# A change to a kernel

A Trainium2 kernel in Tile for eight cores. Each change is traced through the code before it is run; then its result is given, and at the end why.

## The inputs

From the reference program:

~~~python
kernel_name = 'mk_recurrent_d1_jaxref_r8_b316b1'
~~~

The reference program's inputs, by name, type and shape, before any split over the cores:

~~~text
L0_attn_u: bfloat16 [4, 256, 256]
L0_attn_W_in: bfloat16 [1156, 256]
L0_attn_W_conv: bfloat16 [640, 1, 4]
L0_attn_b_conv: bfloat16 [640]
L0_attn_dt_bias: bfloat16 [4]
L0_attn_A_log: bfloat16 [4]
L0_attn_D: bfloat16 [4]
L0_attn_norm_w: bfloat16 [512]
L0_attn_W_out: bfloat16 [256, 512]
L0_ffn_wg: bfloat16 [256, 8]
L0_ffn_fc1_w: bfloat16 [8, 256, 1024]
L0_ffn_fc1_b: bfloat16 [8, 1024]
L0_ffn_fc2_w: bfloat16 [8, 1024, 256]
L0_ffn_fc2_b: bfloat16 [8, 256]
~~~

## The kernel

This version passes the check below. Parts that the changes do not touch are left out, as marked.

~~~python
import numpy as np
import ml_dtypes
import concourse.bass as bass
import concourse.tile as tile
from concourse import mybir
BF = mybir.dt.bfloat16
F32 = mybir.dt.float32
ACT = mybir.ActivationFunctionType
ALU = mybir.AluOpType
AX = mybir.AxisListType
ET = mybir.EngineType
GROUPS = [list(range(8))]
def input_shard_spec():
    e8 = ("core_a", "core_b", "hbm")
    return {
        "L0_ffn_fc1_w": (e8, None, None),
        "L0_ffn_fc1_b": (e8, None),
        "L0_ffn_fc2_w": (e8, None, None),
        "L0_ffn_fc2_b": (e8, None),
        "L0_attn_dt_bias": ("hbm",),
        "L0_attn_A_log": ("hbm",),
        "L0_attn_D": ("hbm",),
        "L0_attn_norm_w": ("hbm",),
        "L0_attn_W_out": (None, "hbm"),
    }
def kernel(tc, ins, outs):
    nc = tc.nc
    u = ins["L0_attn_u"][:].flatten_outer_dims()
    w_in, w_conv, b_conv = ins["L0_attn_W_in"], ins["L0_attn_W_conv"], ins["L0_attn_b_conv"]
    out = outs[0]
    pt_d = nc.inline_tensor(np.eye(8, dtype=np.float32), name="ptab")
    V, S, G, T = nc.vector, nc.scalar, nc.gpsimd, nc.tensor
    with tc.sbuf_pool(name="sb", bufs=1) as sb, tc.psum_pool(name="ps", bufs=1) as ps:
        def pst(tag, name, shape=(128, 512), dtype=F32):
            return ps.tile(list(shape), dtype, name=name, tag=tag, bufs={"t": 2, "l": 1, "g": 2, "m": 3}[tag])
        def sbt(name, shape, dtype=BF):
# ... lines 37 to 43 stand in the diff
        winz = sbt("winz", [128, 2, 256])
        wdt = sbt("wdt", [2, 256])
        wcv = sbt("wcv", [128, 5, 4])
        fc1 = sbt("fc1", [128, 2, 1024])
        fc2 = sbt("fc2", [128, 8, 256])
        wout = sbt("wout", [128, 2, 256])
        nwr = sbt("nwr", [2, 128])
        dpar = sbt("dpar", [128, 2])
        alog = sbt("alog", [128, 2])
        dtb = sbt("dtb", [128, 2])
        b1 = sbt("b1", [128, 8])
        b2 = sbt("b2", [1, 256])
        bcv = sbt("bcv", [1, 640])
        ident = sbt("ident", [128, 128])
        ustr = sbt("ustr", [128, 128])
        lstr = sbt("lstr", [128, 128])
        n256 = sbt("n256", [128, 128])
        maskn = sbt("maskn", [128, 384])
        iota = sbt("iota", [128, 256])
        uif = sbt("uif", [128, 128], F32)
        onesf = sbt("onesf", [128, 128], F32)
        zero = sbt("zero", [128, 512])
        ones = sbt("ones", [128, 256])
        mean_w = sbt("mean_w", [128, 128])
        epst = sbt("epst", [128, 1], F32)
        onet = sbt("onet", [128, 1], F32)
        mhalf = sbt("mhalf", [128, 1], F32)
        c01 = sbt("c01", [128, 2], F32)
# ... lines 72 to 78 stand in the diff
        ssend = sbt("ssend", [128, 260])
        srecv = sbt("srecv", [128, 8, 260])
        full = sbt("full", [128, 8, 256])
        def bc128(ap):
            return ap[:].unsqueeze(0).to_broadcast([128, 2])
        with tc.manual_schedule(engines={ET.SP}):
# ... lines 85 to 102 stand in the diff
            sy(out=xo[:], in_=u[bass.ds(pid * 128, 128), :])
        ENG = {ET.PE, ET.Activation, ET.DVE, ET.Pool}
        with tc.manual_schedule(engines=ENG):
            S.preload_act_table_set("natural_log_exp_and_others")
            S.dma_start(out=wg[:], in_=ins["L0_ffn_wg"][:, :].rearrange("(k p) e -> p k e", p=128))
# ... lines 108 to 114 stand in the diff
            V.memset(ones[:], 1.0)
            V.memset(onesf[:], 1.0)
            V.memset(epst[:], 1e-5)
            V.memset(onet[:], 1.0)
            V.memset(mhalf[:], -0.5)
            V.memset(c01[:, 0:1], 0.0)
            V.memset(c01[:, 1:2], 1.0)
# ... lines 122 to 223 stand in the diff
            wdr = sbt("wdr", [128, 2, 2], F32)
            wds = sbt("wds", [128, 2, 2, 2])
            wdmS = sbt("wdmS", [128, 2], F32)
            S.copy(out=wdmS[:], in_=wdm[:])
            G.tensor_tensor(out=wdr[:], in0=wdT[:], in1=wdmS[:].unsqueeze(1).to_broadcast([128, 2, 2]), op=ALU.subtract)
# ... lines 229 to 293 stand in the diff
            for k in range(2):
# ... lines 295 to 319 stand in the diff
                G.tensor_tensor(out=diag[:, t0 * 4:t1 * 4], in0=ident[:].unsqueeze(1).to_broadcast([128, n, 128]),
# ... lines 321 to 347 stand in the diff
                    for k in range(2):
                        T.matmul(xp[:, i, :], winT[:, k, 256 + t * 128:384 + t * 128], xmT[:, k, :], start=(k == 0), stop=(k == 1))
                V.tensor_copy(out=xpre[:, ts[0]:ts[0] + len(ts), 4:260], in_=xp[:, 0:len(ts), :])
            xc = sbt("xc", [128, 2, 256])
            bc = sbt("bc", [64, 2, 256])
            th = sbt("th", [128, 4, 256])
            def conv_bc():
                bcp = pst("m", "bcp", (64, 2, 256))
                for i in range(2):
                    for k in range(4):
                        T.matmul(bcp[:, i, :], diag[:, 8 + k, i * 64:(i + 1) * 64], xpre[:, 2, 1 + k:257 + k], start=(k == 0), stop=False)
                    T.matmul(bcp[:, i, :], bcx[:, 256 + i * 64:320 + i * 64], onerow, start=False, stop=True)
                S.activation(out=th[0:64, 2:4, :], in_=bcp[:], func=ACT.Tanh, scale=0.5)
                V.scalar_tensor_tensor(out=bc[:], in0=th[0:64, 2:4, :], scalar=1.0, in1=bcp[:], op0=ALU.add, op1=ALU.mult)
            def conv_x():
                cp = pst("m", "cp", (128, 2, 256))
                for t in range(2):
                    for k in range(4):
                        T.matmul(cp[:, t, :], diag[:, t * 4 + k, :], xpre[:, t, 1 + k:257 + k], start=(k == 0), stop=False)
                    T.matmul(cp[:, t, :], bcx[:, t * 128:(t + 1) * 128], onerow, start=False, stop=True)
                S.activation(out=th[:, 0:2, :], in_=cp[:], func=ACT.Tanh, scale=0.5)
                V.scalar_tensor_tensor(out=xc[:], in0=th[:, 0:2, :], scalar=1.0, in1=cp[:], op0=ALU.add, op1=ALU.mult)
            hT = sbt("hT", [128, 8, 256])
            def ffn1(mm):
                hp = pst("g", f"hp{mm}", (128, 2, 256))
                for i in range(2):
                    m = mm * 2 + i
                    for k in range(2):
                        T.matmul(hp[:, i, :], fc1[:, k, m:1024:8], dT[:, k, :], start=(k == 0), stop=(k == 1))
                for i in range(2):
                    m = mm * 2 + i
# ... lines 379 to 384 stand in the diff
            T.matmul(cc_p[:, 0, :], uif[:], adt[:, 0, :], start=True, stop=True)
            T.matmul(cc_p[:, 1, :], uif[:], adt[:, 1, :], start=True, stop=False)
            T.matmul(cc_p[:, 1, :], onesf[:], adt[:, 0, :], start=False, stop=True)
            cown = sbt("cown", [128, 2, 2], F32)
            csb = sbt("csb", [128, 2, 3, 2])
            cr1 = sbt("cr1", [128, 2, 2], F32)
            bias = sbt("bias", [128, 2, 2], F32)
            V.tensor_copy(out=cown[:], in_=cc_p[:])
            G.tensor_copy(out=csb[:, :, 0, :], in_=cown[:])
            G.tensor_tensor(out=cr1[:], in0=cown[:], in1=csb[:, :, 0, :], op=ALU.subtract)
# ... lines 395 to 412 stand in the diff
            z8 = sbt("z8", [128, 8], F32)
            V.tensor_reduce(out=z8[:], in_=ex[:, :, 0:8], axis=AX.X, op=ALU.add)
# ... lines 415 to 456 stand in the diff
                    j = jj * 2 + i
                    for c in range(2):
                        T.matmul(yp[:, i, :], PT[:, c, j * 128:(j + 1) * 128], eo[:, c, :], start=(c == 0), stop=(c == 1))
                if jj % 2 == 0:
# ... lines 461 to 466 stand in the diff
            cc.wait_inc(recv, n, acquire=[yrecv[:]])
        with tc.manual_schedule(engines=ENG):
            zs = sbt("zs", [128, 2, 256])
            zt = sbt("zt", [128, 2, 256])
            wzp = pst("t", "wzp", (128, 2, 256), BF)
            for k in range(2):
                for t in range(2):
                    T.transpose(wzp[:, k, t * 128:(t + 1) * 128], winz[:, t, k * 128:(k + 1) * 128], ident[:])
            V.tensor_copy(out=winT[:, :, 0:256], in_=wzp[:])
            zp = pst("m", "zp", (128, 2, 256))
            for t in range(2):
                for k in range(2):
                    T.matmul(zp[:, t, :], winT[:, k, t * 128:(t + 1) * 128], xmT[:, k, :], start=(k == 0), stop=(k == 1))
            S.activation(out=zt[:], in_=zp[:], func=ACT.Tanh, scale=0.5)
            V.scalar_tensor_tensor(out=zs[:], in0=zt[:], scalar=1.0, in1=zp[:], op0=ALU.add, op1=ALU.mult)
            g_p = pst("m", "g_p", (128, 384))
            T.matmul(g_p[:, 0:256], bc[:, 0, 0:128], bc[:, 1, :], start=True, stop=True)
            T.matmul(g_p[:, 256:384], bc[:, 0, 128:256], bc[:, 1, 128:256], start=True, stop=True)
            Gm = sbt("Gm", [128, 384])
            V.tensor_scalar(out=Gm[:], in0=g_p[:], scalar1=0.125, scalar2=None, op0=ALU.mult)
            xkp = pst("t", "xkp", (128, 4, 128), BF)
            for j in range(2):
                for h in range(2):
                    T.transpose(xkp[:, j * 2 + h, :], xc[:, h, j * 128:(j + 1) * 128], ident[:])
            xtk = sbt("xtk", [128, 4, 128])
            V.tensor_tensor(out=xtk[:], in0=xkp[:], in1=dt[:].unsqueeze(2).to_broadcast([128, 4, 128]), op=ALU.mult)
            MT = sbt("MT", [128, 2, 384])
            V.tensor_tensor(out=MT[:], in0=E[:], in1=Gm[:].unsqueeze(1).to_broadcast([128, 2, 384]), op=ALU.mult)
            y_p = pst("m", "y_p", (128, 2, 256))
            for h in range(2):
                T.matmul(y_p[:, h, :], dI[:, h, :], xc[:, h, :], start=True, stop=False)
                T.matmul(y_p[:, h, :], xtk[:, h, :], MT[:, h, 0:256], start=False, stop=False)
                T.matmul(y_p[:, h, 128:256], xtk[:, 2 + h, :], MT[:, h, 256:384], start=False, stop=True)
            gT = sbt("gT", [128, 2, 256])
            V.tensor_tensor(out=gT[:], in0=y_p[:], in1=zs[:], op=ALU.mult)
            gsq = sbt("gsq", [128, 2, 256])
            V.tensor_tensor(out=gsq[:], in0=gT[:], in1=gT[:], op=ALU.mult)
            nw_p = pst("t", "nw_p", (128, 2), BF)
            T.transpose(nw_p[:], nwr[:], ident[0:2, 0:2])
            nwc = sbt("nwc", [128, 2], F32)
            V.tensor_copy(out=nwc[:], in_=nw_p[:])
            wop = pst("t", "wop", (128, 2, 256), BF)
            for c in range(2):
                for t in range(2):
                    T.transpose(wop[:, c, t * 128:(t + 1) * 128], wout[:, t, c * 128:(c + 1) * 128], ident[:])
            woT = sbt("woT", [128, 2, 256])
            V.tensor_tensor(out=woT[:], in0=wop[:], in1=nwc[:].unsqueeze(2).to_broadcast([128, 2, 256]), op=ALU.mult)
            ms_p = pst("l", "ms_p", (128, 2))
            s_p = pst("m", "s_p", (128, 2, 256))
            for j in range(2):
                for c in range(2):
                    T.matmul(ms_p[:, j:j + 1], gsq[:, c, j * 128:(j + 1) * 128], ones[:, 0:1], start=(c == 0), stop=(c == 1))
                for c in range(2):
                    T.matmul(s_p[:, j, :], gT[:, c, j * 128:(j + 1) * 128], woT[:, c, :], start=(c == 0), stop=(c == 1))
            S.copy(out=ssend[:, 0:256], in_=s_p[:, bass.ds(1 - apar, 1), :].rearrange("p a f -> p (a f)"))
            moth = sbt("moth", [128, 1], F32)
            S.copy(out=moth[:], in_=ms_p[:, bass.ds(1 - apar, 1)])
            V.tensor_copy(out=ssend[:, 256:257], in_=moth[:])
            V.tensor_tensor(out=ssend[:, 257:258], in0=moth[:], in1=ssend[:, 256:257], op=ALU.subtract)
            smine = sbt("smine", [128, 256], F32)
            mmine = sbt("mmine", [128, 1], F32)
            S.copy(out=smine[:], in_=s_p[:, bass.ds(apar, 1), :].rearrange("p a f -> p (a f)"))
            S.copy(out=mmine[:], in_=ms_p[:, bass.ds(apar, 1)])
            V.memset(ssend[:, 258:260], 0.0)
        with tc.collective(replica_groups=GROUPS, shared_outs=[srecv[:]], sems=1, stream="c") as cc:
            (recv,) = cc.sems
            n = cc.remote_dma_broadcast_einops(srecv[:], ssend[:], remote_sem=recv, repeat="R p f -> S p R f")
            cc.wait_inc(recv, n, acquire=[srecv[:]])
        with tc.manual_schedule(engines=ENG):
            peer = (apid // 2) * 2 + (1 - apar)
            sth = sbt("sth", [128, 260], F32)
            S.copy(out=sth[:], in_=srecv[:, bass.ds(peer, 1), :].rearrange("p a f -> p (a f)"))
            msv = sbt("msv", [128, 1], F32)
            V.tensor_scalar(out=msv[:], in0=sth[:, 256:257], scalar1=mmine[:], scalar2=sth[:, 257:258], op0=ALU.add, op1=ALU.add)
            V.tensor_scalar(out=msv[:], in0=msv[:], scalar1=1.0 / 512.0, scalar2=4e-5, op0=ALU.mult, op1=ALU.add)
            rrs = sbt("rrs", [128, 1], F32)
            G.tensor_tensor(out=rrs[:], in0=msv[:], in1=mhalf[:], op=ALU.pow)
            s_sb = sbt("s_sb", [128, 256], F32)
            V.tensor_tensor(out=s_sb[:], in0=smine[:], in1=sth[:, 0:256], op=ALU.add)
            V.tensor_scalar(out=s_sb[:], in0=s_sb[:], scalar1=rrs[:], scalar2=0.5, op0=ALU.mult, op1=ALU.mult)
            fy = pst("g", "fy", (128, 256))
            for r in range(8):
                T.matmul(fy[:], ident[:], yrecv[:, r, :], start=(r == 0), stop=(r == 7))
            ft = sbt("ft", [128, 256], F32)
            S.activation(out=ft[:], in_=fy[:], func=ACT.Tanh, scale=0.5)
            pr = sbt("pr", [128, 256], F32)
            V.scalar_tensor_tensor(out=pr[:], in0=ft[:], scalar=1.0, in1=fy[:], op0=ALU.add, op1=ALU.mult)
            V.tensor_tensor(out=pr[:], in0=pr[:], in1=s_sb[:], op=ALU.mult)
            fin = sbt("fin", [128, 256])
            V.tensor_tensor(out=fin[:], in0=pr[:], in1=xo[:], op=ALU.add)
# ... lines 557 to 561 left out
~~~

## The check

Each version is built for the chip and then run in the instruction-level simulator with its race detector on. The run must end, and the outputs must be finite and agree with the reference within bounds. A version can fail by a data race, a semaphore race, a deadlock, NaN or inf, wrong values, a read of memory that it has not written, or a refusal by the build. The simulator fills memory that was never written with NaN and refuses most reads of bytes that still belong to an earlier tile. Tile gives a tile its slot at its first write; tiles of one tag take their slots in the order in which the code first writes them, while other ready work may be reordered; a deadlock over slots is found when the kernel is built.

## Change 1, to the kernel above

~~~diff
--- before.py
+++ after.py
@@ -37,7 +37,6 @@
             return sb.tile(list(shape), dtype, name=name)
         x = sbt("x", [128, 8, 256])
         ptab = sbt("ptabt", [128, 8], F32)
-        xm = sbt("xm", [128, 2, 256])
         xo = sbt("xo", [128, 256])
         wg = sbt("wg", [128, 2, 8])
         winx = sbt("winx", [128, 3, 256])
@@ -72,7 +71,7 @@
         mkp = sbt("mkp", [128, 17])
         xpre = sbt("xpre", [128, 3, 260])
         onerow = ones[0:1, :]
-        xr = u.rearrange("(p n) d -> p n d", n=8)
+        xr = u.rearrange("(n p) d -> p n d", p=128)
         sy = nc.sync.dma_start
         ysend = sbt("ysend", [128, 8, 256])
         yrecv = sbt("yrecv", [128, 8, 256])
@@ -85,18 +84,18 @@
             for q in range(4):
                 sy(out=x[:, 2 * q:2 * q + 2, :], in_=xr[:, 2 * q:2 * q + 2, :])
             sy(out=winx[:, 2, :], in_=w_in[1024:1152, :])
+            sy(out=wcv[:], in_=w_conv[:, 0, :].rearrange("(t p) k -> p t k", p=128))
             pid = nc.sync.partition_id()
             par = pid % 2
             sy(out=winx[:, 0:2, :], in_=w_in[bass.ds(par * 256 + 512, 256), :].rearrange("(t p) d -> p t d", p=128))
-            sy(out=wcv[:], in_=w_conv[:, 0, :].rearrange("(t p) k -> p t k", p=128))
             sy(out=alog[:], in_=bc128(ins["L0_attn_A_log"]))
             sy(out=dtb[:], in_=bc128(ins["L0_attn_dt_bias"]))
             sy(out=fc1[:], in_=ins["L0_ffn_fc1_w"][0].rearrange("(k p) h -> p k h", p=128))
             sy(out=b1[:], in_=ins["L0_ffn_fc1_b"][0].rearrange("(p m) -> p m", m=8))
             sy(out=bcv[:], in_=b_conv[:].unsqueeze(0))
-            sy(out=winz[:], in_=w_in[bass.ds(par * 256, 256), :].rearrange("(t p) d -> p t d", p=128))
             sy(out=b2[:], in_=ins["L0_ffn_fc2_b"][:, :])
             sy(out=fc2[:], in_=ins["L0_ffn_fc2_w"][0].rearrange("(p m) d -> p m d", m=8))
+            sy(out=winz[:], in_=w_in[bass.ds(par * 256, 256), :].rearrange("(t p) d -> p t d", p=128))
             sy(out=dpar[:], in_=bc128(ins["L0_attn_D"]))
             sy(out=nwr[:], in_=ins["L0_attn_norm_w"][:].rearrange("(c p) -> c p", p=128))
             sy(out=wout[:], in_=ins["L0_attn_W_out"][:, :].rearrange("(t p) c -> p t c", p=128))
@@ -108,7 +107,6 @@
             apid = nc.scalar.partition_id()
             apar = apid % 2
             S.dma_start(out=ptab[:], in_=pt_d[bass.ds(apid, 1), :].to_broadcast([128, 8]))
-            S.dma_start(out=xm[:], in_=u[bass.ds((apid // 2) * 256, 256), :].rearrange("(j p) d -> p j d", p=128))
             S.dma_start(out=wdt[:], in_=w_in[bass.ds(apar * 2 + 1152, 2), :])
             V.memset(zero[:], 0.0)
             V.memset(mean_w[:], 1.0 / 256.0)
@@ -122,102 +120,123 @@
             V.memset(mkp[:, 0:1], 0.0)
             V.memset(xpre[:, :, 0:4], 0.0)
             V.memset(maskn[:, 128:256], 0.0)
+            wgs = sbt("wgs", [128, 2, 3, 10])
+            V.memset(wgs[:, :, 0, 9:10], 1.0)
+            V.memset(wgs[:, :, 1:3, 9:10], 0.0)
+            vpid = nc.vector.partition_id()
+            vb = vpid // 2
+            ppid = nc.tensor.partition_id()
+            pb = ppid // 2
             def tri(out_, in_, step, cm, op, fill, n=128):
                 G.affine_select(out=out_, in_=in_, pattern=[[step, n]], compare_op=op, fill=fill, base=0, channel_multiplier=cm)
             tri(ident[:], ones[:, 0:128], -1, 1, ALU.is_equal, 0.0)
             G.iota(iota[:], pattern=[[1, 256]], base=-256, channel_multiplier=0, allow_small_or_imprecise_dtypes=True)
             tri(ustr[:], ones[:, 0:128], 1, -1, ALU.is_gt, 0.0)
             tri(lstr[:], ones[:, 0:128], -1, 1, ALU.is_gt, 0.0)
+            G.tensor_scalar(out=n256[:], in0=ident[:], scalar1=-256.0, scalar2=None, op0=ALU.mult)
+            tri(uif[:], onesf[:], 1, -1, ALU.is_ge, 0.0)
+            t2 = sbt("t2", [6, 2])
+            G.tensor_tensor(out=t2[:], in0=ident[0:6, 0:2], in1=ident[0:6, 2:4], op=ALU.add)
+            G.tensor_tensor(out=t2[:], in0=t2[:], in1=ident[0:6, 4:6], op=ALU.add)
+            sel = sbt("sel", [6, 2, 128])
+            G.tensor_copy(out=sel[:], in_=t2[:].unsqueeze(2).to_broadcast([6, 2, 128]))
+            G.tensor_scalar(out=maskn[:, 0:128], in0=lstr[:], scalar1=-1e30, scalar2=None, op0=ALU.mult)
+            G.tensor_scalar(out=maskn[:, 256:384], in0=lstr[:], scalar1=-1e30, scalar2=None, op0=ALU.mult)
             dz = pst("m", "dz")
             def dummy(n, w=512):
                 for _ in range(n):
                     T.matmul(dz[:, 0:w], zero[:, 0:128], zero[:, 0:w], start=True, stop=True)
             dummy(3)
+            st = sbt("st", [128, 8, 6], F32)
+            xT = sbt("xT", [128, 2, 1024])
+            lg_sb = sbt("lgs", [128, 8, 10], F32)
+            def x_t(q, e):
+                tp = pst("t", f"xtp{q}", (128, 2, 256), BF)
+                for k in range(2):
+                    for jj in range(2):
+                        T.transpose(tp[:, k, jj * 128:(jj + 1) * 128], x[:, 2 * q + jj, k * 128:(k + 1) * 128], ident[:])
+                if e is S:
+                    S.copy(out=xT[:, :, q * 256:(q + 1) * 256], in_=tp[:])
+                else:
+                    V.tensor_copy(out=xT[:, :, q * 256:(q + 1) * 256], in_=tp[:])
+            def stats(j):
+                V.bn_stats(out=st[:, j, :], in_=x[:, j, :])
+            x_t(0, S)
             wmp = pst("l", "wmp", (128, 8))
             for k in range(2):
                 T.matmul(wmp[:], mean_w[:], wg[:, k, :], start=(k == 0), stop=(k == 1))
-            wgs = sbt("wgs", [128, 2, 3, 9])
             r0 = sbt("r0", [128, 2, 8], F32)
+            wgo = sbt("wgo", [128, 2, 3, 8], F32)
+            stats(0)
             V.tensor_tensor(out=r0[:], in0=wg[:], in1=wmp[:].unsqueeze(1).to_broadcast([128, 2, 8]), op=ALU.subtract)
-            G.tensor_copy(out=wgs[:, :, 0, 0:8], in_=r0[:])
-            G.tensor_tensor(out=r0[:], in0=r0[:], in1=wgs[:, :, 0, 0:8], op=ALU.subtract)
-            G.tensor_copy(out=wgs[:, :, 1, 0:8], in_=r0[:])
-            G.tensor_tensor(out=wgs[:, :, 2, 0:8], in0=r0[:], in1=wgs[:, :, 1, 0:8], op=ALU.subtract)
-            wgo = sbt("wgo", [128, 2, 3, 8], F32)
-            G.tensor_tensor(out=wgo[:], in0=wgs[:, :, :, 0:8],
+            x_t(1, V)
+            V.tensor_copy(out=wgs[:, :, 0, 0:8], in_=r0[:])
+            V.tensor_tensor(out=r0[:], in0=r0[:], in1=wgs[:, :, 0, 0:8], op=ALU.subtract)
+            x_t(2, S)
+            V.tensor_copy(out=wgs[:, :, 1, 0:8], in_=r0[:])
+            V.tensor_tensor(out=wgs[:, :, 2, 0:8], in0=r0[:], in1=wgs[:, :, 1, 0:8], op=ALU.subtract)
+            V.tensor_tensor(out=wgo[:], in0=wgs[:, :, :, 0:8],
                             in1=ptab[:].unsqueeze(1).unsqueeze(1).to_broadcast([128, 2, 3, 8]), op=ALU.mult)
-            st = sbt("st", [128, 10, 6], F32)
-            xT = sbt("xT", [128, 2, 1024])
-            lg = pst("l", "lg", (128, 8, 27))
-            lg_sb = sbt("lgs", [128, 8, 9], F32)
+            stats(1)
+            with nc.allow_low_precision("one-hot sum is exact"):
+                V.tensor_reduce(out=wgs[:, :, :, 8:9], in_=wgo[:], axis=AX.X, op=ALU.add)
+            x_t(3, S)
+            lg = pst("l", "lg", (128, 8, 30))
             def logits(q):
                 for j in (2 * q, 2 * q + 1):
                     for k in range(2):
                         T.matmul(lg[:, j, :], xT[:, k, j * 128:(j + 1) * 128], wgs[:, k].rearrange("p t e -> p (t e)"),
                                  start=(k == 0), stop=(k == 1))
+            stats(2)
+            stats(3)
+            ss = sbt("ss", [128, 4], F32)
+            sj = sbt("sj", [128, 256])
+            for j in range(4, 8):
+                S.activation(out=sj[:], in_=x[:, j, :], func=ACT.Square, accum_out=ss[:, j - 4:j - 3])
             for q in range(4):
-                tp = pst("t", f"xtp{q}", (128, 2, 256), BF)
-                for k in range(2):
-                    for jj in range(2):
-                        T.transpose(tp[:, k, jj * 128:(jj + 1) * 128], x[:, 2 * q + jj, k * 128:(k + 1) * 128], ident[:])
-                S.copy(out=xT[:, :, q * 256:(q + 1) * 256], in_=tp[:])
-                if q < 3:
-                    for jj in range(2):
-                        V.bn_stats(out=st[:, 2 * q + jj, :], in_=x[:, 2 * q + jj, :])
-                if q == 2:
-                    with nc.allow_low_precision("one-hot sum is exact"):
-                        V.tensor_reduce(out=wgs[:, :, :, 8:9], in_=wgo[:], axis=AX.X, op=ALU.add)
-                dummy(1)
-                if q == 3:
-                    for qq in range(3):
-                        logits(qq)
-            logits(3)
+                logits(q)
+            dummy(3)
             V.tensor_reduce(out=lg_sb[:], in_=lg[:].rearrange("p n (t e) -> p n e t", t=3), axis=AX.X, op=ALU.add)
-            V.bn_stats(out=st[:, 6, :], in_=x[:, 6, :])
             gt = sbt("gt", [128, 8, 8])
             V.tensor_tensor(out=gt[:], in0=lg_sb[:, :, 0:8], in1=lg_sb[:, :, 8:9].to_broadcast([128, 8, 8]), op=ALU.is_gt)
-            V.bn_stats(out=st[:, 7, :], in_=x[:, 7, :])
-            mu = sbt("mu", [128, 10, 1], F32)
-            df = sbt("df", [128, 10, 1], F32)
-            m2 = sbt("m2", [128, 10, 1], F32)
-            rs = sbt("rs", [128, 10], F32)
-            nmr = sbt("nmr", [128, 10], F32)
-            lv = sbt("lv", [128, 10], F32)
+            smv = lg_sb[:, 4:8, 9:10]
+            V.tensor_scalar(out=st[:, 4:8, 1:2], in0=smv, scalar1=1.0 / 256.0, scalar2=None, op0=ALU.mult)
+            mu = sbt("mu", [128, 8, 1], F32)
+            df = sbt("df", [128, 8, 1], F32)
+            m2 = sbt("m2", [128, 8, 1], F32)
+            rs = sbt("rs", [128, 8], F32)
+            nmr = sbt("nmr", [128, 8], F32)
+            lv = sbt("lv", [128, 8], F32)
             rank = sbt("rank", [128, 8], F32)
             V.tensor_reduce(out=rank[:], in_=gt[:], axis=AX.X, op=ALU.add)
-            V.bn_stats(out=st[:, 8, :], in_=xm[:, 0, :])
+            V.tensor_scalar(out=st[:, 4:8, 4:5], in0=smv, scalar1=1.0 / 256.0, scalar2=None, op0=ALU.mult)
             mk = mkp[:, 1:17]
             V.tensor_tensor(out=mk.rearrange("p (s n) -> p s n", s=2), in0=rank[:].unsqueeze(1).to_broadcast([128, 2, 8]),
                             in1=c01[:].unsqueeze(2).to_broadcast([128, 2, 8]), op=ALU.is_equal)
+            sm2 = sbt("sm2", [128, 4], F32)
+            V.scalar_tensor_tensor(out=sm2[:], in0=smv[:, :, 0], scalar=-1.0 / 256.0, in1=smv[:, :, 0], op0=ALU.mult, op1=ALU.mult)
             sc = sbt("sc", [128, 17])
             V.tensor_tensor_scan(out=sc[:], data0=ones[:, 0:17], data1=mkp[:], initial=0.0, op0=ALU.mult, op1=ALU.add)
-            V.bn_stats(out=st[:, 9, :], in_=xm[:, 1, :])
-            G.tensor_scalar(out=n256[:], in0=ident[:], scalar1=-256.0, scalar2=None, op0=ALU.mult)
             pos = pst("l", "pos", (128, 2, 8))
             T.matmul(pos[:], n256[:], mk, start=True, stop=False)
-            T.matmul(pos[:], ident[:], sc[:, 0:16], start=False, stop=False)
-            T.matmul(pos[:], ustr[:], sc[:, 8:17:8].unsqueeze(2).to_broadcast([128, 2, 8]), start=False, stop=False)
-            T.matmul(pos[:, 1, :], lstr[:], sc[:, 8:9].to_broadcast([128, 8]), start=False, stop=True)
+            T.matmul(pos[:], ustr[:], mk, start=False, stop=False)
+            T.matmul(pos[:], ones[:, 0:128], sc[:, 0:16], start=False, stop=True)
             V.tensor_tensor(out=df[:], in0=st[:, :, 1:2], in1=st[:, :, 4:5], op=ALU.subtract)
-            V.tensor_tensor(out=m2[:], in0=st[:, :, 2:3], in1=st[:, :, 5:6], op=ALU.add)
+            V.tensor_tensor(out=m2[:, 0:4], in0=st[:, 0:4, 2:3], in1=st[:, 0:4, 5:6], op=ALU.add)
             posc = sbt("posc", [128, 8], F32)
             V.tensor_reduce(out=posc[:], in_=pos[:].rearrange("p s n -> p n s"), axis=AX.X, op=ALU.min)
+            V.tensor_tensor(out=m2[:, 4:8, 0], in0=sm2[:], in1=ss[:], op=ALU.add)
             V.scalar_tensor_tensor(out=df[:], in0=df[:], scalar=64.0, in1=df[:], op0=ALU.mult, op1=ALU.mult)
             winT = sbt("winT", [128, 2, 640])
             wdT = sbt("wdT", [128, 2, 2])
             wbp = pst("t", "wbp", (128, 2, 386), BF)
             for k in range(2):
-                for t in range(3):
+                T.transpose(wbp[:, k, 384:386], wdt[:, k * 128:(k + 1) * 128], ident[0:2, 0:2])
+                T.transpose(wbp[:, k, 256:384], winx[:, 2, k * 128:(k + 1) * 128], ident[:])
+            for k in range(2):
+                for t in range(2):
                     T.transpose(wbp[:, k, t * 128:(t + 1) * 128], winx[:, t, k * 128:(k + 1) * 128], ident[:])
-                T.transpose(wbp[:, k, 384:386], wdt[:, k * 128:(k + 1) * 128], ident[0:2, 0:2])
             S.copy(out=wdT[:], in_=wbp[:, :, 384:386])
-            S.copy(out=winT[:, :, 256:640], in_=wbp[:, :, 0:384])
-            mtr = pst("t", "mtr", (128, 2, 2, 128), BF)
-            for k in range(2):
-                for j in range(2):
-                    T.transpose(mtr[:, k, j, :], xm[:, j, k * 128:(k + 1) * 128], ident[:])
-            xmr = sbt("xmr", [128, 2, 2, 128])
-            S.copy(out=xmr[:], in_=mtr[:])
             wdm = pst("m", "wdm", (128, 2))
             for k in range(2):
                 T.matmul(wdm[:], mean_w[:], wdT[:, k, :], start=(k == 0), stop=(k == 1))
@@ -229,65 +248,82 @@
             G.tensor_copy(out=wds[:, :, 0, :], in_=wdr[:])
             G.tensor_tensor(out=wds[:, :, 1, :], in0=wdr[:], in1=wds[:, :, 0, :], op=ALU.subtract)
             dt_p = pst("m", "dt_p", (128, 2, 4))
-            for j in range(2):
-                for k in range(2):
-                    T.matmul(dt_p[:, j, :], xmr[:, k, j, :], wds[:, k].rearrange("p t h -> p (t h)"), start=(k == 0), stop=(k == 1))
+            def dt_mm():
+                for j in range(2):
+                    for k in range(2):
+                        T.matmul(dt_p[:, j, :], xT[:, k, bass.ds(pb * 256 + j * 128, 128)], wds[:, k].rearrange("p t h -> p (t h)"),
+                                 start=(k == 0), stop=(k == 1))
             P = sbt("P", [128, 8, 256])
             pa = sbt("pa", [128, 256])
             def onehot(e, j):
                 e.tensor_scalar(out=P[:, j, :], in0=iota[:], scalar1=posc[:, j:j + 1], scalar2=None, op0=ALU.is_equal)
+            dps = [pst("g", f"dp{i}", (128, 256)) for i in range(2)]
+            def disp(j):
+                for i in range(2):
+                    T.matmul(dps[i][:], P[:, j, i * 128:(i + 1) * 128], x[:, j, :], start=(j == 0), stop=(j == 7))
             onehot(V, 0)
             V.tensor_tensor(out=m2[:], in0=m2[:], in1=df[:], op=ALU.add)
             onehot(G, 5)
+            onehot(G, 7)
             S.activation(out=lv[:], in_=m2[:, :, 0], func=ACT.Ln, scale=1.0 / 256.0, bias=epst[:])
             S.activation(out=rs[:], in_=lv[:], func=ACT.Exp, scale=-0.5)
-            S.activation(out=pa[:], in_=iota[:], func=ACT.Abs, scale=-1.0, bias=posc[:, 6:7])
-            S.activation(out=P[:, 6, :], in_=pa[:], func=ACT.Relu, scale=-1.0, bias=onet[:])
             V.tensor_tensor(out=mu[:], in0=st[:, :, 1:2], in1=st[:, :, 4:5], op=ALU.add)
             onehot(V, 1)
             V.scalar_tensor_tensor(out=nmr[:], in0=mu[:, :, 0], scalar=-0.5, in1=rs[:], op0=ALU.mult, op1=ALU.mult)
+            aug = sbt("aug", [128, 8, 6])
+            V.tensor_copy(out=aug[:, :, 0], in_=rs[:])
+            V.tensor_copy(out=aug[:, :, 2], in_=nmr[:])
+            onehot(V, 2)
+            V.tensor_tensor(out=aug[:, :, 1], in0=rs[:], in1=aug[:, :, 0], op=ALU.subtract)
+            V.tensor_tensor(out=aug[:, :, 3], in0=nmr[:], in1=aug[:, :, 2], op=ALU.subtract)
+            disp(0)
+            disp(1)
+            disp(5)
+            dt_mm()
             dv0, dv, da, de, du, dl, dd, dr, dq, dt = [sbt("sp%d" % i, [128, 4], F32) for i in range(10)]
-            V.tensor_reduce(out=dv0[:], in_=dt_p[:].rearrange("p j (t h) -> p (j) h t", t=2), axis=AX.X, op=ALU.add)
-            onehot(V, 2)
+            v22 = lambda t: t[:].rearrange("p (j h) -> p j h", j=2)
+            S.activation(out=pa[:], in_=iota[:], func=ACT.Abs, scale=-1.0, bias=posc[:, 6:7])
+            S.activation(out=P[:, 6, :], in_=pa[:], func=ACT.Relu, scale=-1.0, bias=onet[:])
+            onehot(V, 3)
             m1 = sbt("m1", [128, 8], F32)
             V.tensor_reduce(out=m1[:], in_=lg_sb[:, :, 0:8], axis=AX.X, op=ALU.max)
-            V.tensor_tensor(out=dv[:].rearrange("p (j h) -> p j h", j=2), in0=dv0[:].rearrange("p (j h) -> p j h", j=2),
-                            in1=rs[:, 8:10].unsqueeze(2).to_broadcast([128, 2, 2]), op=ALU.mult)
-            onehot(V, 3)
-            V.tensor_tensor(out=dv[:].rearrange("p (j h) -> p j h", j=2), in0=dv[:].rearrange("p (j h) -> p j h", j=2),
-                            in1=dtb[:].unsqueeze(1).to_broadcast([128, 2, 2]), op=ALU.add)
+            V.tensor_reduce(out=v22(dv0), in_=dt_p[:].rearrange("p j (t h) -> p j h t", t=2), axis=AX.X, op=ALU.add)
+            onehot(V, 4)
+            V.tensor_tensor(out=v22(dv), in0=v22(dv0), in1=rs[:, bass.ds(vb * 2, 2)].unsqueeze(2).to_broadcast([128, 2, 2]), op=ALU.mult)
             qd = sbt("qd", [128, 8, 9], F32)
-            V.tensor_tensor(out=qd[:], in0=lg_sb[:], in1=m1[:].unsqueeze(2).to_broadcast([128, 8, 9]), op=ALU.subtract)
+            V.tensor_tensor(out=qd[:], in0=lg_sb[:, :, 0:9], in1=m1[:].unsqueeze(2).to_broadcast([128, 8, 9]), op=ALU.subtract)
+            V.tensor_tensor(out=v22(dv), in0=v22(dv), in1=dtb[:].unsqueeze(1).to_broadcast([128, 2, 2]), op=ALU.add)
+            V.tensor_tensor(out=qd[:], in0=qd[:], in1=rs[:].unsqueeze(2).to_broadcast([128, 8, 9]), op=ALU.mult)
             V.scalar_tensor_tensor(out=da[:], in0=dv[:], scalar=-1.0, in1=dv[:], op0=ALU.mult, op1=ALU.min)
-            V.tensor_tensor(out=qd[:], in0=qd[:], in1=rs[:, 0:8].unsqueeze(2).to_broadcast([128, 8, 9]), op=ALU.mult)
+            xnm = sbt("xnm", [128, 2, 256])
+            def own_norm(j):
+                V.tensor_scalar(out=xnm[:, j, :], in0=x[:, bass.ds(vb * 2 + j, 1), :].rearrange("p a f -> p (a f)"),
+                                scalar1=rs[:, bass.ds(vb * 2 + j, 1)], scalar2=nmr[:, bass.ds(vb * 2 + j, 1)],
+                                op0=ALU.mult, op1=ALU.add)
+            own_norm(0)
             aexp = sbt("aexp", [128, 2], F32)
             S.activation(out=aexp[:], in_=alog[:], func=ACT.Exp)
-            S.activation(out=de[:], in_=da[:], func=ACT.Exp)
-            onehot(V, 4)
-            onehot(V, 7)
-            V.tensor_scalar(out=du[:], in0=de[:], scalar1=1.0, scalar2=None, op0=ALU.add)
             ex = sbt("ex", [128, 8, 9], F32)
             S.activation(out=ex[:], in_=qd[:], func=ACT.Exp)
+            S.activation(out=de[:], in_=da[:], func=ACT.Exp)
+            V.tensor_scalar(out=du[:], in0=de[:], scalar1=1.0, scalar2=None, op0=ALU.add)
+            own_norm(1)
             S.activation(out=dl[:], in_=du[:], func=ACT.Ln)
             S.preload_act_table_set("gelu_and_others")
-            aug = sbt("aug", [128, 8, 6])
-            G.tensor_copy(out=aug[:, :, 0], in_=rs[:, 0:8])
-            G.tensor_copy(out=aug[:, :, 2], in_=nmr[:, 0:8])
-            G.tensor_tensor(out=aug[:, :, 1], in0=rs[:, 0:8], in1=aug[:, :, 0], op=ALU.subtract)
-            G.tensor_tensor(out=aug[:, :, 3], in0=nmr[:, 0:8], in1=aug[:, :, 2], op=ALU.subtract)
-            xnm = sbt("xnm", [128, 2, 256])
-            for j in range(2):
-                V.tensor_scalar(out=xnm[:, j, :], in0=xm[:, j, :], scalar1=rs[:, 8 + j:9 + j], scalar2=nmr[:, 8 + j:9 + j],
-                                op0=ALU.mult, op1=ALU.add)
-            dps = [pst("g", f"dp{i}", (128, 256)) for i in range(2)]
-            order = (0, 1, 2, 5, 3, 4, 6, 7)
-            for n, j in enumerate(order):
-                for i in range(2):
-                    T.matmul(dps[i][:], P[:, j, i * 128:(i + 1) * 128], x[:, j, :], start=(n == 0), stop=(n == 7))
+            wcx = sbt("wcx", [128, 3, 4])
+            bcx = sbt("bcx", [1, 384])
+            S.copy(out=wcx[:, 2, :], in_=wcv[:, 4, :])
+            S.copy(out=wcx[:, 0:2, :], in_=wcv[:, bass.ds(apar * 2, 2), :])
+            S.copy(out=winT[:, :, 256:640], in_=wbp[:, :, 0:384])
+            S.copy(out=bcx[:, 0:256], in_=bcv[:, bass.ds(apar * 256, 256)])
+            S.copy(out=bcx[:, 256:384], in_=bcv[:, 512:640])
             sl_p = pst("l", "sl_p", (128, 2, 4))
+            for j in (2, 3, 4, 6):
+                disp(j)
             for i in range(2):
-                for j in range(8):
-                    T.matmul(sl_p[:, i, :], P[:, j, i * 128:(i + 1) * 128], aug[:, j, 0:4], start=(j == 0), stop=(j == 7))
+                for jj in range(8):
+                    T.matmul(sl_p[:, i, :], P[:, jj, i * 128:(i + 1) * 128], aug[:, jj, 0:4], start=(jj == 0), stop=(jj == 7))
+            disp(7)
             sl = sbt("sl", [128, 4], F32)
             V.tensor_reduce(out=sl[:], in_=sl_p[:].rearrange("p i (a t) -> p (i a) t", t=2), axis=AX.X, op=ALU.add)
             mtp = pst("m", "mtp", (128, 2, 2, 128), BF)
@@ -295,25 +331,28 @@
                 for j in range(2):
                     T.transpose(mtp[:, k, j, :], xnm[:, j, k * 128:(k + 1) * 128], ident[:])
             dn = sbt("dn", [128, 2, 256])
-            V.tensor_scalar(out=dn[:, 0, :], in0=dps[0][:], scalar1=sl[:, 0:1], scalar2=sl[:, 1:2], op0=ALU.mult, op1=ALU.add)
-            S.activation(out=dn[:, 1, :], in_=dps[1][:], func=ACT.Identity, scale=sl[:, 2:3], bias=sl[:, 3:4])
-            xmT = sbt("xmT", [128, 2, 256])
-            V.tensor_copy(out=xmT[:], in_=mtp[:].rearrange("p k j l -> p k (j l)"))
+            for i in range(2):
+                V.tensor_scalar(out=dn[:, i, :], in0=dps[i][:], scalar1=sl[:, 2 * i:2 * i + 1], scalar2=sl[:, 2 * i + 1:2 * i + 2],
+                                op0=ALU.mult, op1=ALU.add)
+            PT = sbt("PT", [128, 2, 1024])
+            ptp = []
+            def p_t(i):
+                tp = pst("t", f"ptp{i}", (128, 1024), BF)
+                for j in range(8):
+                    T.transpose(tp[:, j * 128:(j + 1) * 128], P[:, j, i * 128:(i + 1) * 128], ident[:])
+                ptp.append(tp)
             dT = sbt("dT", [128, 2, 256])
             dtp = pst("t", "dtp", (128, 2, 256), BF)
             for i in range(2):
                 for k in range(2):
                     T.transpose(dtp[:, k, i * 128:(i + 1) * 128], dn[:, i, k * 128:(k + 1) * 128], ident[:])
-            V.tensor_copy(out=dT[:, 0, :], in_=dtp[:, 0, :])
-            S.copy(out=dT[:, 1, :], in_=dtp[:, 1, :])
+            V.tensor_copy(out=dT[:], in_=dtp[:])
+            xmT = sbt("xmT", [128, 2, 256])
+            V.tensor_copy(out=xmT[:], in_=mtp[:].rearrange("p k j l -> p k (j l)"))
+            p_t(0)
+            S.copy(out=PT[:, 0, :], in_=ptp[0][:])
             b1f = sbt("b1f", [128, 8], F32)
             G.tensor_copy(out=b1f[:], in_=b1[:])
-            wcx = sbt("wcx", [128, 3, 4])
-            bcx = sbt("bcx", [1, 384])
-            S.copy(out=wcx[:, 0:2, :], in_=wcv[:, bass.ds(apar * 2, 2), :])
-            S.copy(out=bcx[:, 0:256], in_=bcv[:, bass.ds(apar * 256, 256)])
-            S.copy(out=wcx[:, 2, :], in_=wcv[:, 4, :])
-            S.copy(out=bcx[:, 256:384], in_=bcv[:, 512:640])
             diag = sbt("diag", [128, 12, 128])
             def mk_diag(t0, t1):
                 n = (t1 - t0) * 4
@@ -321,27 +360,15 @@
                                 in1=wcx[:, t0:t1].rearrange("p t k -> p (t k)").unsqueeze(2).to_broadcast([128, n, 128]), op=ALU.mult)
             mk_diag(2, 3)
             mk_diag(0, 2)
-            tri(uif[:], onesf[:], 1, -1, ALU.is_ge, 0.0)
-            t2 = sbt("t2", [6, 2])
-            G.tensor_tensor(out=t2[:], in0=ident[0:6, 0:2], in1=ident[0:6, 2:4], op=ALU.add)
-            G.tensor_tensor(out=t2[:], in0=t2[:], in1=ident[0:6, 4:6], op=ALU.add)
-            sel = sbt("sel", [6, 2, 128])
-            G.tensor_copy(out=sel[:], in_=t2[:].unsqueeze(2).to_broadcast([6, 2, 128]))
-            G.tensor_scalar(out=maskn[:, 0:128], in0=lstr[:], scalar1=-1e30, scalar2=None, op0=ALU.mult)
-            G.tensor_scalar(out=maskn[:, 256:384], in0=lstr[:], scalar1=-1e30, scalar2=None, op0=ALU.mult)
-            dph = sbt("dph", [128, 2], F32)
-            G.tensor_scalar(out=dph[:], in0=dpar[:], scalar1=0.5, scalar2=None, op0=ALU.mult)
-            dI = sbt("dI", [128, 2, 128])
-            G.tensor_tensor(out=dI[:], in0=ident[:].unsqueeze(1).to_broadcast([128, 2, 128]),
-                            in1=dph[:].unsqueeze(2).to_broadcast([128, 2, 128]), op=ALU.mult)
-            V.tensor_scalar(out=dd[:], in0=du[:], scalar1=-1.0, scalar2=1e-30, op0=ALU.add, op1=ALU.add)
-            V.reciprocal(out=dr[:], in_=dd[:])
-            V.tensor_tensor(out=dr[:], in0=dr[:], in1=de[:], op=ALU.mult)
-            V.scalar_tensor_tensor(out=dq[:], in0=dl[:], scalar=1e-30, in1=dr[:], op0=ALU.add, op1=ALU.mult)
-            V.scalar_tensor_tensor(out=dt[:], in0=dv[:], scalar=0.0, in1=dq[:], op0=ALU.max, op1=ALU.add)
+            def softplus():
+                V.tensor_scalar(out=dd[:], in0=du[:], scalar1=-1.0, scalar2=1e-30, op0=ALU.add, op1=ALU.add)
+                V.reciprocal(out=dr[:], in_=dd[:])
+                V.tensor_tensor(out=dr[:], in0=dr[:], in1=de[:], op=ALU.mult)
+                V.scalar_tensor_tensor(out=dq[:], in0=dl[:], scalar=1e-30, in1=dr[:], op0=ALU.add, op1=ALU.mult)
+                V.scalar_tensor_tensor(out=dt[:], in0=dv[:], scalar=0.0, in1=dq[:], op0=ALU.max, op1=ALU.add)
+                V.scalar_tensor_tensor(out=adt[:], in0=v22(dt), scalar=-1.0,
+                                       in1=aexp[:].unsqueeze(1).to_broadcast([128, 2, 2]), op0=ALU.mult, op1=ALU.mult)
             adt = sbt("adt", [128, 2, 2], F32)
-            V.scalar_tensor_tensor(out=adt[:], in0=dt[:].rearrange("p (j h) -> p j h", j=2), scalar=-1.0,
-                                   in1=aexp[:].unsqueeze(1).to_broadcast([128, 2, 2]), op0=ALU.mult, op1=ALU.mult)
             def proj(ts):
                 xp = pst("m", f"xp{ts[0]}", (128, 2, 256))
                 for i, t in enumerate(ts):
@@ -379,6 +406,7 @@
                     S.activation(out=hT[:, m, :], in_=hp[:, i, :], func=ACT.Gelu, bias=b1f[:, m:m + 1])
             proj((2,))
             ffn1(0)
+            softplus()
             proj((0, 1))
             ffn1(1)
             cc_p = pst("l", "cc_p", (128, 2, 2))
@@ -395,18 +423,6 @@
             G.tensor_copy(out=csb[:, :, 1, :], in_=cr1[:])
             G.tensor_tensor(out=csb[:, :, 2, :], in0=cr1[:], in1=csb[:, :, 1, :], op=ALU.subtract)
             G.tensor_scalar(out=bias[:], in0=cown[:], scalar1=-1.0, scalar2=None, op0=ALU.mult)
-            conv_bc()
-            ffn1(2)
-            conv_x()
-            ffn1(3)
-            S.preload_act_table_set("exp_and_others")
-            PT = sbt("PT", [128, 2, 1024])
-            def p_t(i):
-                tp = pst("t", f"ptp{i}", (128, 1024), BF)
-                for j in range(8):
-                    T.transpose(tp[:, j * 128:(j + 1) * 128], P[:, j, i * 128:(i + 1) * 128], ident[:])
-                V.tensor_copy(out=PT[:, i, :].rearrange("c (p n) -> c p n", n=8), in_=tp[:].rearrange("c (n p) -> c p n", n=8))
-            p_t(0)
             e8 = sbt("e8", [128, 8, 8], F32)
             for j in range(8):
                 V.max(out=e8[:, j, :], in_=ex[:, j, 0:8])
@@ -415,42 +431,52 @@
             p1 = sbt("p1", [128, 8], F32)
             V.reciprocal(out=p1[:], in_=z8[:])
             gs = sbt("gs", [128, 8], F32)
-            G.tensor_tensor(out=gs[:], in0=e8[:, :, 0], in1=e8[:, :, 1], op=ALU.add)
-            G.tensor_tensor(out=gs[:], in0=gs[:], in1=p1[:], op=ALU.mult)
-            G.tensor_scalar(out=gs[:], in0=gs[:], scalar1=1e-9, scalar2=None, op0=ALU.max)
+            V.tensor_tensor(out=gs[:], in0=e8[:, :, 0], in1=e8[:, :, 1], op=ALU.add)
+            V.tensor_tensor(out=gs[:], in0=gs[:], in1=p1[:], op=ALU.mult)
+            V.tensor_scalar(out=gs[:], in0=gs[:], scalar1=1e-9, scalar2=None, op0=ALU.max)
             V.reciprocal(out=gs[:], in_=gs[:])
             ga = sbt("ga", [128, 8], F32)
             G.tensor_tensor(out=ga[:], in0=ex[:, :, 8], in1=p1[:], op=ALU.mult)
             G.tensor_tensor(out=ga[:], in0=ga[:], in1=gs[:], op=ALU.mult)
             G.tensor_copy(out=aug[:, :, 4], in_=ga[:])
             G.tensor_tensor(out=aug[:, :, 5], in0=ga[:], in1=aug[:, :, 4], op=ALU.subtract)
+            ffn1(2)
+            ffn1(3)
+            conv_bc()
+            conv_x()
+            S.preload_act_table_set("exp_and_others")
+            ct_p = pst("t", "ct_p", (6, 2, 128), BF)
+            for j in range(2):
+                T.transpose(ct_p[:, j, :], csb[:, j].rearrange("p t h -> p (t h)"), ident[:])
+            cT = sbt("cT", [6, 256])
+            V.tensor_copy(out=cT[:], in_=ct_p[:].rearrange("p j l -> p (j l)"))
             p_t(1)
+            V.tensor_copy(out=PT[:, 1, :], in_=ptp[1][:])
             gc_p = pst("l", "gc_p", (128, 2, 2))
             for i in range(2):
                 for j in range(8):
                     T.matmul(gc_p[:, i, :], P[:, j, i * 128:(i + 1) * 128], aug[:, j, 4:6], start=(j == 0), stop=(j == 7))
             gc = sbt("gc", [128, 2], F32)
             V.tensor_reduce(out=gc[:], in_=gc_p[:], axis=AX.X, op=ALU.add)
-            ct_p = pst("t", "ct_p", (6, 2, 128), BF)
-            for j in range(2):
-                T.transpose(ct_p[:, j, :], csb[:, j].rearrange("p t h -> p (t h)"), ident[:])
-            cT = sbt("cT", [6, 256])
-            V.tensor_copy(out=cT[:], in_=ct_p[:].rearrange("p j l -> p (j l)"))
-            eo = sbt("eo", [128, 2, 256])
-            for i in range(2):
-                ep = pst("g", f"ep{i}", (128, 256))
-                T.matmul(ep[:], onerow[:, 0:128], b2[:], start=True, stop=False)
-                for m in range(8):
-                    T.matmul(ep[:], hT[:, m, i * 128:(i + 1) * 128], fc2[:, m, :], start=False, stop=(m == 7))
-                V.tensor_scalar(out=eo[:, i, :], in0=ep[:], scalar1=gc[:, i:i + 1], scalar2=None, op0=ALU.mult)
             E = sbt("E", [128, 2, 384])
-            for h in range(2):
+            def decays(h):
                 dif = pst("m", f"dif{h}", (128, 384))
                 T.matmul(dif[:], ident[:], maskn[:], start=True, stop=False)
                 T.matmul(dif[:, 0:256], sel[:, h, :], cT[:], start=False, stop=False)
                 T.matmul(dif[:, 256:384], sel[:, h, :], cT[:, 128:256], start=False, stop=True)
                 S.activation(out=E[:, h, 0:256], in_=dif[:, 0:256], func=ACT.Exp, bias=bias[:, 0, h:h + 1])
                 S.activation(out=E[:, h, 256:384], in_=dif[:, 256:384], func=ACT.Exp, bias=bias[:, 1, h:h + 1])
+            eo = sbt("eo", [128, 2, 256])
+            def ffn2(i):
+                ep = pst("g", f"ep{i}", (128, 256))
+                T.matmul(ep[:], onerow[:, 0:128], b2[:], start=True, stop=False)
+                for m in range(8):
+                    T.matmul(ep[:], hT[:, m, i * 128:(i + 1) * 128], fc2[:, m, :], start=False, stop=(m == 7))
+                V.tensor_scalar(out=eo[:, i, :], in0=ep[:], scalar1=gc[:, i:i + 1], scalar2=None, op0=ALU.mult)
+            ffn2(0)
+            decays(0)
+            ffn2(1)
+            decays(1)
             for jj in range(4):
                 yp = pst("g", f"yp{jj}", (128, 2, 256))
                 for i in range(2):
@@ -461,6 +487,11 @@
                     V.tensor_copy(out=ysend[:, jj * 2:jj * 2 + 2, :], in_=yp[:])
                 else:
                     S.copy(out=ysend[:, jj * 2:jj * 2 + 2, :], in_=yp[:])
+            dph = sbt("dph", [128, 2], F32)
+            G.tensor_scalar(out=dph[:], in0=dpar[:], scalar1=0.5, scalar2=None, op0=ALU.mult)
+            dI = sbt("dI", [128, 2, 128])
+            G.tensor_tensor(out=dI[:], in0=ident[:].unsqueeze(1).to_broadcast([128, 2, 128]),
+                            in1=dph[:].unsqueeze(2).to_broadcast([128, 2, 128]), op=ALU.mult)
         with tc.collective(replica_groups=GROUPS, shared_outs=[yrecv[:]], sems=1, stream="a") as cc:
             (recv,) = cc.sems
             n = cc.remote_dma_broadcast_einops(yrecv[:], ysend[:], remote_sem=recv, rearrange="R p S f -> S p R f")
~~~

### Trace

1. The diff in order.
- `xm` goes. `xr` becomes `"(n p) d -> p n d"`, so `x[p, n]` is token 128n+p.
- SP: the `wcv` and `winz` loads change place. ACT: the `xm` load goes.
- Setup: `wgs` grows to [128,2,3,10]; `vb` and `pb` are new; `uif`, `sel`, `maskn` and `n256` move earlier on Pool.
- Router: `x_t` uses tag t; `lg` is (128,8,30), tag l; bn_stats runs on tiles 0-3 only, with `Square`+`accum_out` and a ones column for tiles 4-7.
- Ranking: three matmuls into `pos`.
- `wbp` transposes are reordered; `mtr` and `xmr` go; `dt_mm` reads `xT` at `pb`.
- `disp`, `aug`, `own_norm` and `wcx` move; `P[7]` goes to Pool; `sl_p` comes before `disp(7)`.
- `PT` is copied straight; `p_t(0)`, `softplus`, the gating, `ct_p`, `decays`, `ffn2` and `dI` move.

2. Does every consumer follow the new token layout? `yp` for block j takes `PT[:, c, j*128:(j+1)*128]`. The new `p_t` puts `P[:, j, ...]` transposed at `tp[:, j*128:(j+1)*128]`, and PT is a plain copy, so column 128j+p is token 128j+p. The old copy permuted p-major tokens to reach the same contiguous order. `ysend[:, j, :]` keeps its meaning. Own tokens start at 256·(pid//2): tiles 2vb and 2vb+1, and `xT` columns pb*256+j*128. For pid=7 this is tiles 6,7 and columns 768..1023, in bounds; for pid=0 it is tiles 0,1. Layout agrees.

3. Ranking. `mkp` has 17 columns with column 0 zero, so inclusive scan column c is the count over (s,n) columns before c. `ones[:,0:128]` against `sc[:,0:16]` sums that over all partitions: all earlier tiles, and for s=1 all of s=0. `ustr` keeps column > partition, so as the stationary operand it counts earlier partitions of the same tile. `n256` adds -256 on selected entries. A first token gives -256, the first value of `iota`; a 256th gives -1; unselected entries are nonnegative and match nothing. Per-partition counts of at most 16 are exact in bf16. All three matmuls cover the same 16 columns, start first and stop last. The order is token order with first choices ahead, as the old four matmuls gave.

4. Can the statistics read unwritten `st` entries for tiles 4-7? bn_stats writes rows 0-3 in full. For 4-7 only columns 1 and 4 are written, both sum/256. `df` reads columns 1 and 4 of all rows, giving 0 for 4-7. `m2[:,0:4]` reads columns 2 and 5 of rows 0-3 only; `m2[:,4:8,0]` is `sm2+ss` = Σx² − (Σx)²/256, which is 256·var. `mu` reads columns 1 and 4. Columns 2 and 5 of rows 4-7 have no reader. The sum comes from column 9: 1 at t=0 and 0 at t=1,2, set by memset over both k. Reduced over t this is Σx with fp32 accumulation in PSUM. Rows 4-7 divide by 256 through `scale=1/256`, as rows 0-3 do. The values hold.

5. `wgs` writers before `logits`: columns 0:8 for t=0,1,2 on DVE, column 8 by the reduce of `wgo`, column 9 by memset. All thirty columns are written. `lg` is 8·30·4=960 bytes, one bank; its eight groups run one after another, so a start that clears the bank's bits spoils no open group (the Trainium skill's PSUM page makes the clear bank-wide over the written quadrants). `lg_sb` has ten columns, and `qd` now slices 0:9, matching its shape. `m1` uses 0:8. The `rs` broadcast is [128,8,9]. Shapes agree.

6. `dps`: starts at j==0, stops at j==7; issue order is 0,1,5,2,3,4,6,7, so start is first and stop last. `dt_mm` and `sl_p` intervene in other tags, hence other banks. `sl_p` reads every `P[:, jj]`: 0-4 from DVE, 5 and 7 from Pool, 6 from ACT, all before it in code; `aug[:,:,0:4]` is written on DVE before `disp(0)`. Columns 4:6 are written before `gc_p`. No unwritten operand.

7. Slots. Tag t (2): xtp0 a, xtp1 b, xtp2 a, xtp3 b, wbp a, dtp b, ptp0 a, ct_p b, ptp1 a, wzp b. `ptp0` needs `wbp` freed; its last reader, `S.copy(out=winT...)`, stands before the `disp(2)` loop and depends only on earlier transposes. `ct_p` needs `dtp` read by DVE, and `ptp1` needs ACT's PT copy; both stand earlier. Tag l (1): wmp, lg, pos, sl_p, cc_p, gc_p, ms_p, each reduced or copied before its successor. Tag m (3): dz, wdm, dt_p, mtp. `mtp` takes dz's slot, and the last `dummy(3)` precedes it on the same PE queue; then xp2, xp0, bcp, cp, dif0, dif1, each with earlier readers. Tag g: dp0, dp1, hp0..hp3, ep0, ep1, yp. `hp0` needs `dn`. No slot waits forward.

8. Queue cycles? ACT runs `ex`, `de`, then `dl`; `dl` needs `du`, which DVE issues after `own_norm(0)` and which needs only `de`; `de` needs `da`, earlier on DVE. DVE's `dv0` needs `dt_mm`, behind `disp(5)`, which needs Pool's `P[5]`, which needs `posc`, earlier on DVE. `dt_mm` needs `wds` from Pool, issued before its one-hots. ACT's `wcx` and `bcx` copies wait on SP loads that wait on no compute. No cycle appears.

9. `adt` is created after the `softplus` body is written but before the call, and the call precedes `cc_p`, its reader. `dt` feeds `xtk` later. `dI` is now written by Pool at the end of the first ENG block, ahead of `y_p`. `sel`, `uif` and `lstr` sources come earlier on Pool, with `ones` and `onesf` memset on DVE before. `ident` precedes `t2` and `n256`. Tile tracks these Pool-to-Pool and cross-engine dependencies.

10. Engine legality. Pool's new work touches SBUF only; the moves of `wgo` and `gs` to DVE have SBUF inputs. `dn` reads one PSUM tensor with pointer scalars. bf16 transposes into `wbp` start at byte 768 or 1540 with even lengths, on 4-byte boundaries. `Square` runs in the log/exp set; the Trainium skill's ScalarE page says cheap functions fill every set, without naming square there. The reduce into bf16 column 8 remains under `allow_low_precision`.

11. Register offsets: PE takes `xT[:, k, bass.ds(pb * 256 + j * 128, 128)]` as stationary operand, and DVE takes `rs[:, bass.ds(vb * 2 + j, 1)]` as a pointer scalar. Each register comes from its own engine's `partition_id()`, and the offsets move along the free dimension, leaving dim 0 whole. The Trainium skill does not say whether a pointer scalar's address may sit in a register; nothing printed forbids it. The whole of `xT` and `rs` is written before either read.

12. No fault is found. The riskiest new access is the dynamic own-tile read in `dt_mm` and `own_norm`; `xr`'s new `"(n p) d"` layout makes tile 2·(pid//2)+j exactly the old `xm`, and the earlier `x_t` and `rs` writes cover it. The forecast is that the version passes, with the register-held scalar address as the residual doubt.

Verdict before the run: it passes the check (chance of passing: 77 in 100).

### Result

The version passed the check.

## Why change 1 passed

A near version read memory that it had not written, or went out of bounds:

~~~text
concourse.bass_interp.WorkerFailure: Worker process crashed during simulation: 1 (exit code 1), 2 (exit code 1), 3 (exit code 1), 4 (exit code 1), 5 (exit code 1), 6 (exit code 1), 7 (exit code 1)
Worker 1 raised RuntimeError: Attempt to read data for psum tensor dt_p_327 (id: 11) accessed memory that's uninitialized
(The other workers' errors are in this exception's `raised`, and on stderr.)
~~~

From that version to this one:

~~~diff
--- before.py
+++ after.py
@@ -258,4 +258,8 @@
             def onehot(e, j):
                 e.tensor_scalar(out=P[:, j, :], in0=iota[:], scalar1=posc[:, j:j + 1], scalar2=None, op0=ALU.is_equal)
+            dps = [pst("g", f"dp{i}", (128, 256)) for i in range(2)]
+            def disp(j):
+                for i in range(2):
+                    T.matmul(dps[i][:], P[:, j, i * 128:(i + 1) * 128], x[:, j, :], start=(j == 0), stop=(j == 7))
             onehot(V, 0)
             V.tensor_tensor(out=m2[:], in0=m2[:], in1=df[:], op=ALU.add)
@@ -273,4 +277,8 @@
             V.tensor_tensor(out=aug[:, :, 1], in0=rs[:], in1=aug[:, :, 0], op=ALU.subtract)
             V.tensor_tensor(out=aug[:, :, 3], in0=nmr[:], in1=aug[:, :, 2], op=ALU.subtract)
+            disp(0)
+            disp(1)
+            disp(5)
+            dt_mm()
             dv0, dv, da, de, du, dl, dd, dr, dq, dt = [sbt("sp%d" % i, [128, 4], F32) for i in range(10)]
             v22 = lambda t: t[:].rearrange("p (j h) -> p j h", j=2)
@@ -310,16 +318,11 @@
             S.copy(out=bcx[:, 0:256], in_=bcv[:, bass.ds(apar * 256, 256)])
             S.copy(out=bcx[:, 256:384], in_=bcv[:, 512:640])
-            dps = [pst("g", f"dp{i}", (128, 256)) for i in range(2)]
             sl_p = pst("l", "sl_p", (128, 2, 4))
-            order = (0, 1, 5, 2, 3, 4, 6, 7)
-            for n, j in enumerate(order):
-                if n == 2:
-                    dt_mm()
-                if n == 7:
-                    for i in range(2):
-                        for jj in range(8):
-                            T.matmul(sl_p[:, i, :], P[:, jj, i * 128:(i + 1) * 128], aug[:, jj, 0:4], start=(jj == 0), stop=(jj == 7))
-                for i in range(2):
-                    T.matmul(dps[i][:], P[:, j, i * 128:(i + 1) * 128], x[:, j, :], start=(n == 0), stop=(n == 7))
+            for j in (2, 3, 4, 6):
+                disp(j)
+            for i in range(2):
+                for jj in range(8):
+                    T.matmul(sl_p[:, i, :], P[:, jj, i * 128:(i + 1) * 128], aug[:, jj, 0:4], start=(jj == 0), stop=(jj == 7))
+            disp(7)
             sl = sbt("sl", [128, 4], F32)
             V.tensor_reduce(out=sl[:], in_=sl_p[:].rearrange("p i (a t) -> p (i a) t", t=2), axis=AX.X, op=ALU.add)
~~~

The version could most easily have broken where the own-token `dt_p` product is read. `dt_p` is filled only by calling `dt_mm()`; the `def` issues nothing. Here `dt_mm()` follows `disp(5)` and stands ahead of `V.tensor_reduce(out=v22(dv0), in_=dt_p[:]...)`, so when the reduce is traced the matmuls are already recorded as writers, and it waits for them. The four matmuls write `dt_p[:, 0, :]` and `dt_p[:, 1, :]`, the whole tile.

The near version called `dt_mm()` at `if n == 2:` inside the dispatch loop, which stands after `sl_p` is made, well below the same `dv0` reduce. The reduce therefore came first in code with no earlier writer to depend on, and the simulator reported that `dt_p_327` "accessed memory that's uninitialized". The repair moves `dps` up, puts the dispatch matmuls into a new function `disp` in place of the loop, and calls `dt_mm()` before the reader. Its operands stand earlier too: `xT` from `x_t`, and `wds` from Pool.

The rule, that in straight code Tile gives a read no dependency on a writer issued after it in the code's order, follows from the language's access tracking; the message confirms the unwritten read.

The trace in hindsight. The forecast was right. Step 8 comes nearest: "DVE's `dv0` needs `dt_mm`, behind `disp(5)`" places the call ahead of the reader, but as a cycle test; no step asks outright whether `dt_p` is written before its first read. Step 12 names the own-tile reads in `dt_mm` and `own_norm` as riskiest, while the near fault lay in the output of `dt_mm`. Step 7's slot lists are incomplete: zp, g_p, y_p and s_p follow in tag m, xkp, nw_p and wop in tag t, and fy in tag g; the readers that free their slots also stand earlier. Step 10 is false where it says that the transposes into `wbp` "start at byte 768 or 1540": only the two from `wdt` do, and the six from `winx` start at bytes 0, 256, 512, 772, 1028 and 1284, which are also multiples of 4. Step 11's register-held scalar address is settled for the build and simulator; on a chip, not run.

To carry over. When matmuls are wrapped in a function and the call is moved among other work, check that the call, not the definition, stands before the first instruction that reads the PSUM tile it fills.
